# A change to a kernel

A Trainium2 kernel in Tile for eight cores. Each change is traced through the code before it is run; then its result is given, and at the end why.

## The reference

~~~python
import numpy as np
import jax
import jax.numpy as jnp
def _softmax(x, axis=-1):
    return jax.nn.softmax(x, axis=axis)
def _gelu(x):
    return jax.nn.gelu(x, approximate=True)
def _silu(x):
    return jax.nn.silu(x)
def _sigmoid(x):
    return jax.nn.sigmoid(x)
def _layernorm(x, axis=-1, eps=1e-05):
    m = jnp.mean(x, axis=axis, keepdims=True)
    v = jnp.var(x, axis=axis, keepdims=True)
    return (x - m) / jnp.sqrt(v + eps)
def _scatter_add(tgt, idx, src, axis=0):
    return tgt.at[idx].add(src)
def _segment_sum(src, seg, n):
    return jax.ops.segment_sum(src, seg, n)
kernel_name = 'mk_adj_preln_d1_adj_r2_febfc6'
def setup_float32(seed: int=0):
    np.random.seed(seed)
    _w = jnp.asarray
    def _rec_inputs():
        import jax
        import jax.numpy as jnp
        _gk = jax.random.key(0)
        x = -0.0005207 + 1.001 * jax.random.normal(jax.random.fold_in(_gk, 1), (4096, 128), jnp.float32)
        _w = (1.0 + jnp.arange(4096, dtype=jnp.float32)) ** (-0.5)
        _w = _w / _w.mean()
        _pij = jnp.clip(0.000976562 * _w[:, None] * _w[None, :], 0.0, 1.0)
        _a = jax.random.uniform(jax.random.fold_in(_gk, 2), (4096, 4096)) < _pij
        _a = jnp.logical_or(_a, jnp.eye(4096, dtype=bool))
        _af = _a.astype(jnp.float32)
        adj = _af
        return (x, adj)
    x, adj = _rec_inputs()
    def _L0_gnn_setup():
        import jax, jax.numpy as jnp
        import numpy as np
        EPS = 1e-08
        NEG = -10000000000.0
        def _l2norm(v):
            n = jnp.sqrt(jnp.sum(v * v, axis=-1, keepdims=True))
            return v / jnp.maximum(n, EPS)
        key = jax.random.key(0)
        k1, k2, k3 = jax.random.split(key, 3)
        N, M, D = (4096, 4096, 128)
        x = jax.random.normal(k1, (N, D), dtype=jnp.float32)
        y = jax.random.normal(k2, (M, D), dtype=jnp.float32)
        adj = (jax.random.uniform(k3, (N, M)) < 0.02).astype(jnp.float32)
        adj = adj.at[jnp.arange(N), jnp.arange(N) % M].set(1.0)
        return {'x': x, 'y': y, 'adj': adj}
    _L0_gnn_all = _L0_gnn_setup()
    _L0_gnn_in = {k: v for k, v in _L0_gnn_all.items() if k in ('y',)}
    del _L0_gnn_all
    return {'x': x, 'adj': adj, 'L0_gnn_y': _L0_gnn_in['y']}
def reference_float32(x, adj, L0_gnn_y):
    import jax
    import jax.numpy as jnp
    def _L0_gnn_ref(x, y, adj):
        import jax, jax.numpy as jnp
        import numpy as np
        EPS = 1e-08
        NEG = -10000000000.0
        def _l2norm(v):
            n = jnp.sqrt(jnp.sum(v * v, axis=-1, keepdims=True))
            return v / jnp.maximum(n, EPS)
        cos = _l2norm(x) @ _l2norm(y).T
        masked = cos + (1.0 - adj) * NEG
        P = jax.nn.softmax(masked, axis=-1)
        return 0.5 * (P @ y) + 0.5 * x
    h = jnp.maximum(_layernorm(x, axis=-1), 0.0)
    x = x + _L0_gnn_ref(h, L0_gnn_y, adj)
    return x
_drawn_inputs = setup_float32
def setup_float32(seed=0):
    import zlib
    import numpy as np
    out = dict(_drawn_inputs(seed))
    spreads = {}
    factors = {}
    for name, (base, spread) in spreads.items():
        noise = np.random.default_rng([zlib.crc32(name.encode()), seed]).standard_normal(out[name].shape)
        drawn = base * np.exp(spread * noise) if base else spread * noise
        out[name] = jnp.asarray(drawn.astype(out[name].dtype))
    for name, factor in factors.items():
        out[name] = (out[name] * factor).astype(out[name].dtype)
    return out
def setup_inputs():
    return {k: jnp.asarray(v).astype(jnp.bfloat16) for k, v in setup_float32(0).items()}
def reference(**inputs):
    out = reference_float32(**{k: v.astype(jnp.float32) for k, v in inputs.items()})
    return jax.tree.map(lambda v: v.astype(jnp.bfloat16), out)
~~~

## The kernel

This version passes the check below.

~~~python
import math
from concourse import mybir
from concourse.libnrt import PhysicalAddress, get_dma_mask_from_physical, logical_to_physical_core_id
from concourse.masks import make_identity
BF = mybir.dt.bfloat16
F32 = mybir.dt.float32
ALU = mybir.AluOpType
ACTF = mybir.ActivationFunctionType
N, D, R = 4096, 128, 8
Q = N // R
J = Q // 128
T = N // 128
NY = 4
TY = T // NY
LC = NY - 1
TA = 4
GROUPS = (((0, 2), (2, 2), (4, 4)), ((0, 2), (2, 2), (4, 4)))
LAST = TY
HALF = LAST // 2
STEPS = T - LAST + 2 * HALF
NA = (T - LAST) // TA
TINY = 2.0 ** -60
def input_shard_spec():
    return {
        "x": (("core_a", "core_b", "hbm"), None),
        "adj": (("core_a", "core_b", "hbm"), None),
    }
def kernel(tc, ins, outs):
    nc = tc.nc
    with (
        tc.sbuf_pool(name="const", bufs=1) as cp,
        tc.sbuf_pool(name="work", bufs=10) as wp,
        tc.psum_pool(name="ps_acc", bufs=1) as pacc,
        tc.psum_pool(name="ps_s", bufs=3) as pss,
        tc.psum_pool(name="ps_m", bufs=2) as psm,
    ):
        with tc.manual_schedule():
            body(tc, nc, ins["x"], ins["adj"], ins["L0_gnn_y"], outs[0], cp, wp, pacc, pss, psm)
def body(tc, nc, x, adj, y, out, cp, wp, pacc, pss, psm):
    x_sb = cp.tile([128, J, D], BF, name="x_sb")
    kT0 = cp.tile([128, 1, TY * 128], BF, name="kT0")
    kT12 = cp.tile([128, 1, 2 * TY * 128], BF, name="kT12")
    kT = [kT0, kT12[:, :, 0:TY * 128], kT12[:, :, TY * 128:]]
    adjT = [cp.tile([128, TA, Q], BF, name=f"adjT{c}") for c in range(NA)]
    adjH = [cp.tile([128, LAST, 256], BF, name=f"adjH{h}") for h in range(2)]
    yb = [cp.tile([128, TY, D + 1], BF, name=f"yb{c}") for c in range(NY)]
    nc.sync.dma_start(out=x_sb[:].rearrange("p (h i) d -> p h i d", h=2),
                      in_=x[:, :].rearrange("(h p i) d -> p h i d", h=2, p=128))
    def load_keys(c):
        nc.sync.dma_start_transpose(out=kT[c][:], in_=y[c * TY * 128:(c + 1) * TY * 128, :])
    def load_mask(a):
        nc.sync.dma_start_transpose(out=adjT[a][:], in_=adj[:, a * TA * 128:(a + 1) * TA * 128])
    def load_rows(g):
        k, n = LC * TY + g * h0, h0
        nc.sync.dma_start(out=yb[LC][:, g * n:g * n + n, 0:D], in_=y[k * 128:(k + n) * 128, :].rearrange("(u p) d -> p u d", p=128))
    h0 = TY // 2
    nc.vector.memset(yb[LC][:, :, D:D + 1], 2.0)
    load_keys(0)
    nc.sync.dma_start_transpose(out=kT12[:], in_=y[TY * 128:LC * TY * 128, :])
    load_mask(0)
    load_mask(1)
    load_rows(0)
    load_mask(2)
    load_rows(1)
    for a in range(3, NA):
        load_mask(a)
    for h in range(2):
        nc.sync.dma_start_transpose(out=adjH[h][:], in_=adj[h * 256:h * 256 + 256, NA * TA * 128:])
    nc.scalar.preload_act_table_set("natural_log_exp_and_others")
    zeros = cp.tile([128, Q], BF, name="zeros")
    nc.vector.memset(zeros[:], 0.0)
    every = [[cp.tile([128, n, 2, D], BF, name=f"every{h}{k}") for k, (_, n) in enumerate(GROUPS[h])] for h in range(2)]
    mine = [e[0][:, 0] for e in every]
    for e in every[0]:
        nc.vector.memset(e[:], 0.0)
    ident = cp.tile([128, 128], BF, name="ident")
    make_identity(nc, ident[:])
    ones = cp.tile([128, 1], BF, name="ones")
    nc.gpsimd.memset(ones[:], 1.0)
    mean_w = cp.tile([128, 128], BF, name="mean_w")
    nc.gpsimd.memset(mean_w[:], TINY / N)
    fall = cp.tile([128, D + 1], BF, name="fall")
    nc.gpsimd.memset(fall[:, D:D + 1], 2.0 * TINY)
    ln_half = cp.tile([128, 1], F32, name="ln_half")
    nc.gpsimd.memset(ln_half[:], -math.log(2.0))
    half = cp.tile([128, TY], F32, name="half")
    nc.gpsimd.memset(half[:], -0.5)
    for c in range(LC):
        nc.gpsimd.memset(yb[c][:, :, D:D + 1], 2.0)
    for e in every[1]:
        nc.gpsimd.memset(e[:], 0.0)
    st = cp.tile([128, J, 6], F32, name="st")
    mv = cp.tile([128, J, 2], F32, name="mv")
    veps = cp.tile([128, J], F32, name="veps")
    vs = cp.tile([128, J], F32, name="vs")
    ss = cp.tile([128, J], F32, name="ss")
    lnq = cp.tile([128, J], F32, name="lnq")
    rq = cp.tile([128, J], F32, name="rq")
    rstd = cp.tile([128, J], F32, name="rstd")
    cc = cp.tile([128, J, D], BF, name="cc")
    cs = cp.tile([128, J, D], BF, name="cs")
    qn = cp.tile([128, J, D], BF, name="qn")
    qT = cp.tile([128, 2, 128, 2], BF, name="qT")
    sq = [cp.tile([128, TY * 128], BF, name=f"sq{c}") for c in range(LC)]
    kn = cp.tile([128, TY, D], BF, name="kn")
    knT = cp.tile([128, TY, 128], BF, name="knT")
    ssn = cp.tile([128, TY], F32, name="ssn")
    lnk = cp.tile([128, 2 * TY], F32, name="lnk")
    sqn = cp.tile([128, TY, D], BF, name="sqn")
    misc = pacc.tile([128, 512], F32, name="misc")
    ssk, ymb = misc[:, 0:T], misc[:, 128:128 + D]
    kn_ps = misc[:, 256:512].bitcast(BF).rearrange("p (u k) -> p u k", k=128)
    ssm = cp.tile([128, T], F32, name="ssm")
    rk = cp.tile([128, T], F32, name="rk")
    banks = [pacc.tile([128, 512], F32, name=f"acc{h}") for h in range(2)]
    accA, accB = (b[:, 0:2 * (D + 1)].rearrange("p (i d) -> p i d", i=2) for b in banks)
    acc = [accA[:, 0], accA[:, 1], accB[:, 0], accB[:, 1]]
    base = cp.tile([128, J, D], F32, name="base")
    ysum = cp.tile([128, TA, D], F32, name="ysum")
    ysv = cp.tile([128, TA, D], BF, name="ysv")
    ysumb = cp.tile([128, D], BF, name="ysumb")
    z = cp.tile([128, J], F32, name="z")
    zd = cp.tile([128, J, 128], BF, name="zd")
    r = cp.tile([128, J], F32, name="r")
    yps, ss_, es, ps_ = {}, {}, {}, {}
    done, ahead, exped = 0, 3, 0
    def warm(n):
        w = pss.tile([128, Q], F32, name="s_ps", tag="s")
        for _ in range(n):
            nc.tensor.matmul(w[:], zeros[:, 0:128], zeros[:], start=True, stop=True)
    def square(c, eng, lo=0, hi=TY):
        s = slice(lo * 128, hi * 128)
        eng.tensor_mul(sq[c][:, s], kT[c][:, 0, s], kT[c][:, 0, s])
    def key_sums(c, lo=0, hi=TY):
        for u in range(lo, hi):
            t = c * TY + u
            nc.tensor.matmul(ssk[:, t:t + 1], sq[c][:, u * 128:(u + 1) * 128], ones[:], start=True, stop=True)
    def key_floor(c, lo=0, hi=TY):
        s = slice(c * TY + lo, c * TY + hi)
        nc.vector.tensor_scalar(ssm[:, s], ssn[:, lo:hi] if c == LC else ssk[:, s], 1e-16, None, ALU.max)
    def key_norms(c, lo=0, hi=TY):
        s = slice(c * TY + lo, c * TY + hi)
        key_floor(c, lo, hi)
        nc.gpsimd.tensor_tensor(rk[:, s], ssm[:, s], half[:, 0:hi - lo], ALU.pow)
    def late_norms(lo, hi):
        nonlocal exped
        nc.scalar.activation(lnk[:, 0:hi - lo], ssm[:, lo:hi], ACTF.Ln)
        exped += 1
        exps(exped)
        nc.scalar.activation(rk[:, lo:hi], lnk[:, 0:hi - lo], ACTF.Exp, scale=-0.5)
    def y_transpose(c, lo=0, hi=TY):
        if lo == 0:
            yps[c] = psm.tile([128, TY, 128], BF, name="yps", tag="m")
        for u in range(lo, hi):
            nc.tensor.transpose(yps[c][:, u, :], kT[c][:, 0, u * 128:(u + 1) * 128], ident[:])
    def y_evac(c, lo=0, hi=TY):
        nc.vector.tensor_copy(yb[c][:, lo:hi, 0:D], yps[c][:, lo:hi, :])
    def y_half(c, i):
        return yb[c][:, i * TA:(i + 1) * TA, 0:D]
    def sum_y(c, i):
        nc.gpsimd.tensor_add(ysum[:], ysum[:], y_half(c, i))
    def row_sums(u):
        v = yb[LC][:, u, 0:D]
        nc.vector.scalar_tensor_tensor(sqn[:, u], v, 1.0, v, ALU.mult, ALU.mult, accum_out=ssn[:, u:u + 1])
    def scale_rows(g):
        u = slice(g * h0, g * h0 + h0)
        nc.gpsimd.tensor_mul(kn[:, u], yb[LC][:, u, 0:D], rk[:, LC * TY:][:, u].unsqueeze(2).broadcast_to([128, h0, D]))
    def row_transpose(g):
        for u in range(h0):
            nc.tensor.transpose(kn_ps[:, u], kn[:, g * h0 + u, :], ident[:])
    def row_evac(g):
        nc.vector.tensor_copy(knT[:, g * h0:g * h0 + h0], kn_ps)
    warm(8)
    square(0, nc.gpsimd, 0, h0)
    def query_norm(h):
        c = slice(2 * h, 2 * h + 2)
        nc.vector.tensor_max(ss[:, c], ss[:, c], vs[:, c])
        nc.scalar.activation(lnq[:, c], ss[:, c], ACTF.Ln, scale=65536.0)
    def query_scale(h):
        c = slice(2 * h, 2 * h + 2)
        nc.scalar.activation(rq[:, c], lnq[:, c], ACTF.Exp, scale=-0.5)
    for h in range(2):
        for j in (2 * h, 2 * h + 1):
            nc.vector.bn_stats(st[:, j, :], x_sb[:, j, :])
        for j in (2 * h, 2 * h + 1):
            nc.vector.bn_aggr(mv[:, j, :], st[:, j, :])
        for j in (2 * h, 2 * h + 1):
            nc.vector.tensor_scalar(cc[:, j, :], x_sb[:, j, :], mv[:, j, 0:1], 0.0, ALU.subtract, ALU.max)
            if j < 3:
                nc.scalar.activation(cs[:, j, :], cc[:, j, :], ACTF.Square, accum_out=ss[:, j:j + 1])
        if h:
            query_norm(0)
        nc.vector.tensor_scalar(vs[:, 2 * h:2 * h + 2], mv[:, 2 * h:2 * h + 2, 1], 1e-5, 1e-16, ALU.add, ALU.mult)
    query_scale(0)
    nc.vector.scalar_tensor_tensor(cs[:, 3, :], cc[:, 3, :], 1.0, cc[:, 3, :], ALU.mult, ALU.mult, accum_out=ss[:, 3:4])
    y_transpose(0, 0, 6)
    key_sums(0, 0, h0)
    query_norm(1)
    query_scale(1)
    y_transpose(0, 6, TY)
    qps = [pss.tile([128, 2 * J, 128], BF, name="qps", tag="s") for _ in range(3)]
    key_norms(0, 0, h0)
    for j in range(J):
        nc.vector.tensor_scalar(qn[:, j, :], cc[:, j, :], rq[:, j:j + 1], None, ALU.mult)
        if j == 1:
            nc.vector.tensor_scalar_add(veps[:], mv[:, :, 1], 1e-5)
    for j in range(J):
        if j == 2:
            y_transpose(1, 0, 2)
        nc.tensor.transpose(qps[max(0, j - 1)][:, int(j == 1), :], qn[:, j, :], ident[:])
    y_transpose(1, 2, 4)
    nc.scalar.copy(yb[0][:, 0:2, 0:D], yps[0][:, 0:2, :])
    nc.scalar.activation(qT[:, 0].rearrange("d p i -> d i p"), qps[0][:, 0:2], ACTF.Copy, scale=256.0)
    for i in range(2):
        nc.vector.tensor_scalar(qT[:, 1, :, i], qps[1 + i][:, 0], 256.0, None, ALU.mult)
    square(0, nc.vector, h0, TY)
    square(1, nc.gpsimd, 0, h0)
    nc.scalar.activation(rstd[:], veps[:], ACTF.Ln)
    nc.scalar.activation(rstd[:], rstd[:], ACTF.Exp, scale=-0.5, bias=ln_half[:])
    qTf = qT[:].rearrange("d h p i -> d (h p i)")
    def unit(t):
        v = t - (T - LAST)
        return v // HALF, T - LAST + 2 * (v % HALF)
    def scores(t):
        pool, tag = (psm, "m") if t >= 6 and (t - 6) % 5 in (0, 4) else (pss, "s")
        s_ps = pool.tile([128, Q], F32, name="s_ps", tag=tag)
        if t < T - LAST:
            u = t % TY
            nc.tensor.matmul(s_ps[:], kT[t // TY][:, 0, u * 128:(u + 1) * 128], qTf, start=True, stop=True)
        else:
            h, k = unit(t)
            for m in range(2):
                nc.tensor.matmul(s_ps[:, m * 256:m * 256 + 256], knT[:, k % TY + m], qTf[:, h * 256:h * 256 + 256], start=True, stop=True)
        ss_[t] = s_ps
    def exps(t):
        es[t] = wp.tile([128, Q], BF, name="e")
        ps_[t] = wp.tile([128, 2, 128, 2], BF, name="p")
        nc.scalar.activation(es[t][:], ss_[t][:], ACTF.Exp, scale=rk[:, t:t + 1] if t < T - LAST else 1.0)
    def mask(t):
        p = ps_[t][:].rearrange("k m p i -> k m (p i)")
        if t < T - LAST:
            a = adjT[t // TA][:, t % TA].rearrange("k (m q) -> k m q", m=2)
        else:
            h, k = unit(t)
            a = adjH[h][:, k - T + LAST:k - T + LAST + 2]
        nc.vector.tensor_mul(p, es[t][:].rearrange("k (m q) -> k m q", m=2), a)
    def pv(t):
        order = [(m, i) for i in range(2) for m in range(2)] if t >= T - LAST else [(m, i) for m in range(2) for i in range(2)]
        for m, i in order:
            h, k = (m, t) if t < T - LAST else unit(t)
            if t >= T - LAST:
                k += m
            nc.tensor.matmul(acc[2 * h + i], ps_[t][:, m, :, i], yb[k // TY][:, k % TY, :],
                             start=(t == 0 and i == 0), stop=(k == T - 1), skip_group_check=True)
    def residual(j):
        nc.vector.scalar_tensor_tensor(base[:, j, :], cc[:, j, :], rstd[:, j:j + 1], x_sb[:, j, :], ALU.mult, ALU.add)
    def empty_rows():
        for h, a in enumerate((accA, accB)):
            nc.vector.tensor_scalar(z[:, 2 * h:2 * h + 2], a[:, :, D], 1e-6, None, ALU.is_lt)
    def recip(j):
        nc.vector.reciprocal(r[:, j:j + 1], acc[j][:, D:D + 1])
    def finish(j):
        nc.vector.scalar_tensor_tensor(mine[j // 2][:, j % 2], acc[j][:, 0:D], r[:, j:j + 1], base[:, j, :], ALU.mult, ALU.add)
    es[0] = wp.tile([128, Q], BF, name="e")
    ps_[0] = wp.tile([128, 2, 128, 2], BF, name="p")
    s0 = [pss.tile([128, Q], F32, name="s_ps", tag="s") for _ in range(2)]
    for h in range(2):
        nc.tensor.matmul(s0[h][:, 0:256], kT[0][:, 0, 0:128], qTf[:, h * 256:h * 256 + 256], start=True, stop=True)
        nc.scalar.activation(es[0][:, h * 256:h * 256 + 256], s0[h][:, 0:256], ACTF.Exp, scale=rk[:, 0:1])
        if not h:
            y_transpose(1, 4, TY)
    scores(1)
    key_sums(0, h0, TY)
    scores(2)
    scores(3)
    y_evac(0, 2, TY)
    key_norms(0, h0, TY)
    y_transpose(2)
    y_evac(1, 0, h0)
    square(2, nc.gpsimd, 0, h0)
    def lead(t):
        nonlocal ahead, exped
        while ahead < min(STEPS - 1, t + (4 if t in (0, 4, 5) or 24 < t < 27 else 3 if t < 4 else 5 if t < 25 else 3)):
            ahead += 1
            scores(ahead)
        while exped < min(STEPS - 1, t + 1):
            exped += 1
            exps(exped)
    for t in range(STEPS - HALF):
        lead(t)
        mask(t)
        if t == 0:
            square(1, nc.vector, h0, TY)
        if t == 1:
            y_evac(1, h0, TY)
        if t in (2, 3):
            y_evac(2, (t - 2) * h0, (t - 1) * h0)
        for u in {5: (0,), 6: (1,), 7: (2,), 8: (3,), 9: (4,), 10: (5, 6), 11: (7,)}.get(t, ()):
            row_sums(u)
        if t == 8:
            key_floor(2)
            key_floor(LC, 0, h0)
            sum_y(1, 0)
        if t == 10:
            late_norms(2 * TY, LC * TY + h0)
            scale_rows(0)
            sum_y(1, 1)
        if t == 12:
            key_floor(LC, h0, TY)
        if t == 14:
            late_norms(LC * TY + h0, T)
            scale_rows(1)
            sum_y(LC, 1)
        if t in (14, 18):
            row_transpose((t - 14) // 4)
        if t in (15, 19):
            row_evac((t - 15) // 4)
        if t == 14:
            nc.vector.tensor_add(ysv[:], y_half(2, 0), y_half(2, 1))
        if t == 17:
            nc.vector.tensor_add(ysv[:], ysv[:], y_half(LC, 0))
        if t == 18:
            nc.gpsimd.tensor_add(ysum[:], ysum[:], ysv[:])
            nc.gpsimd.tensor_add(ysum[:, 0:2], ysum[:, 0:2], ysum[:, 2:4])
            nc.gpsimd.tensor_add(ysumb[:], ysum[:, 0], ysum[:, 1])
            nc.gpsimd.tensor_mul(zd[:], ident[:].unsqueeze(1).broadcast_to([128, J, 128]), z[:].unsqueeze(2).broadcast_to([128, J, 128]))
        while done < t - (1 if t < 4 or t > 7 else 2) + 1:
            pv(done)
            done += 1
            if done == 15:
                empty_rows()
        if t == 1:
            key_sums(1)
            key_norms(1)
            square(2, nc.gpsimd, h0, TY)
            nc.gpsimd.tensor_add(ysum[:], y_half(0, 0), y_half(0, 1))
        if t == 7:
            key_sums(2)
        if t in (7, 20, 21, 22):
            residual(max(t - 19, 0))
        if t == 23:
            nc.tensor.matmul(ymb, mean_w[:], ysumb[:], start=True, stop=True)
        if t == 25:
            nc.vector.tensor_copy(fall[:, 0:D], ymb)
    def fallback(j):
        nc.tensor.matmul(acc[j], zd[:, j, :], fall[:], start=False, stop=False, skip_group_check=True)
    o = out[:, :].rearrange("(r h p i) d -> h p r i d", p=128, h=2, i=2)
    with tc.collective(replica_groups=[list(range(R))], shared_outs=[e[:, int(not k):] for ev in every for k, e in enumerate(ev)], sems=sum(map(len, GROUPS)),
                       alternate_barrier_sems=True) as cc_:
        fallback(0)
        fallback(1)
        pv(STEPS - HALF - 1)
        for t in range(STEPS - HALF, STEPS):
            lead(t)
            mask(t)
            if t == STEPS - HALF:
                fallback(2)
                fallback(3)
            if t == STEPS - HALF + 1:
                nc.vector.reciprocal(r[:, 0:2], accA[:, :, D])
            if t == STEPS - HALF + 2:
                finish(0)
            if t == STEPS - 1:
                finish(1)
            pv(t)
        recip(2)
        recip(3)
        finish(2)
        finish(3)
        for arm in tc.SwitchCoreId([mybir.EngineType.Pool, mybir.EngineType.SP], n=256):
            rank = arm.logical % R
            chip = [logical_to_physical_core_id(arm.logical - rank + i, arm.node_id_4, trn_type="TRN2") for i in range(R)]
            masks = [get_dma_mask_from_physical(p, chip[0]) for p in chip]
            sems = iter(cc_.sems)
            pieces = [(every[h][k], *g, next(sems)) for h in range(2) for k, g in enumerate(GROUPS[h])]
            if rank:
                to = PhysicalAddress.from_phys(chip[0])
                for h in range(2):
                    for e, first, n, sem in pieces[h * len(GROUPS[0]):][:len(GROUPS[h])]:
                        if first <= rank < first + n:
                            for i in range(2):
                                cc_.remote_dma(e[:, rank - first, i], mine[h][:, i], remote_sem=sem, pid=to.pnc, routing_id=to.rid,
                                               dma_engine_mask=masks[rank])
            else:
                cc_.wait_entry_barrier(synchronizes=[e[:, int(not first):] for e, first, *_ in pieces])
                for e, first, n, sem in pieces:
                    lo = int(not first)
                    cc_.wait_inc(sem, 2 * sum(m.bit_count() for m in masks[first + lo:first + n]), acquire=[e[:, lo:]])
                for h in range(2):
                    for e, first, n, sem in pieces[h * len(GROUPS[0]):][:len(GROUPS[h])]:
                        nc.sync.dma_start(out=o[h][:, first:first + n], in_=e[:])
~~~

## The check

Each version is built for the chip and then run in the instruction-level simulator with its race detector on. The run must end, and the outputs must be finite and agree with the reference within bounds. A version can fail by a data race, a semaphore race, a deadlock, NaN or inf, wrong values, a read of memory that it has not written, or a refusal by the build. The simulator fills memory that was never written with NaN and refuses most reads of bytes that still belong to an earlier tile. Tile gives a tile its slot at its first write; tiles of one tag take their slots in the order in which the code first writes them, while other ready work may be reordered; a deadlock over slots is found when the kernel is built. The race detector takes semaphore waits and drains, with what follows from them, as order. Queue order serves between TensorE's matmuls and transposes, except in the row-tile case below; on another engine it does not order a compute instruction's write after an earlier compute instruction's read, whatever the distance. It also counts as data races, when nothing orders them, two engines on one PSUM bank and 32-partition quadrant, reads included; two matmuls from different row tiles of one tiling mode into one bank and quadrant; and two Pool instructions in which different Q7 cores both read or both write the same 16 partitions, the cores being counted from each operand's start partition. A wait on an engine's compute instruction covers its earlier compute instructions. Most reads of SBUF or PSUM bytes last written under another tensor's name are refused, padding included.

## Change 1, to the kernel above

~~~diff
--- before.py
+++ after.py
@@ -31,12 +31,10 @@
         tc.sbuf_pool(name="const", bufs=1) as cp,
         tc.sbuf_pool(name="work", bufs=10) as wp,
         tc.psum_pool(name="ps_acc", bufs=1) as pacc,
-        tc.psum_pool(name="ps_s", bufs=3) as pss,
-        tc.psum_pool(name="ps_m", bufs=2) as psm,
     ):
         with tc.manual_schedule():
-            body(tc, nc, ins["x"], ins["adj"], ins["L0_gnn_y"], outs[0], cp, wp, pacc, pss, psm)
-def body(tc, nc, x, adj, y, out, cp, wp, pacc, pss, psm):
+            body(tc, nc, ins["x"], ins["adj"], ins["L0_gnn_y"], outs[0], cp, wp, pacc)
+def body(tc, nc, x, adj, y, out, cp, wp, pacc):
     x_sb = cp.tile([128, J, D], BF, name="x_sb")
     kT0 = cp.tile([128, 1, TY * 128], BF, name="kT0")
     kT12 = cp.tile([128, 1, 2 * TY * 128], BF, name="kT12")
@@ -122,12 +120,18 @@
     z = cp.tile([128, J], F32, name="z")
     zd = cp.tile([128, J, 128], BF, name="zd")
     r = cp.tile([128, J], F32, name="r")
-    yps, ss_, es, ps_ = {}, {}, {}, {}
+    yps, ss_, es, ps_, pair = {}, {}, {}, {}, {}
     done, ahead, exped = 0, 3, 0
+    sb = pacc.tile([128, 3, 512], F32, name="sb")
+    mb = pacc.tile([128, 2, 512], F32, name="mb")
+    ring = {id(sb): 1, id(mb): 0}
+    def bank(b):
+        ring[id(b)] += 1
+        return b[:, (ring[id(b)] - 1) % b.shape[1]]
     def warm(n):
-        w = pss.tile([128, Q], F32, name="s_ps", tag="s")
+        w = bank(sb)
         for _ in range(n):
-            nc.tensor.matmul(w[:], zeros[:, 0:128], zeros[:], start=True, stop=True)
+            nc.tensor.matmul(w, zeros[:, 0:128], zeros[:], start=True, stop=True)
     def square(c, eng, lo=0, hi=TY):
         s = slice(lo * 128, hi * 128)
         eng.tensor_mul(sq[c][:, s], kT[c][:, 0, s], kT[c][:, 0, s])
@@ -150,7 +154,7 @@
         nc.scalar.activation(rk[:, lo:hi], lnk[:, 0:hi - lo], ACTF.Exp, scale=-0.5)
     def y_transpose(c, lo=0, hi=TY):
         if lo == 0:
-            yps[c] = psm.tile([128, TY, 128], BF, name="yps", tag="m")
+            yps[c] = bank(mb).bitcast(BF).rearrange("p (u d) -> p u d", u=TY)
         for u in range(lo, hi):
             nc.tensor.transpose(yps[c][:, u, :], kT[c][:, 0, u * 128:(u + 1) * 128], ident[:])
     def y_evac(c, lo=0, hi=TY):
@@ -198,7 +202,7 @@
     query_norm(1)
     query_scale(1)
     y_transpose(0, 6, TY)
-    qps = [pss.tile([128, 2 * J, 128], BF, name="qps", tag="s") for _ in range(3)]
+    qps = [bank(sb).bitcast(BF).rearrange("p (u d) -> p u d", u=2 * J) for _ in range(3)]
     key_norms(0, 0, h0)
     for j in range(J):
         nc.vector.tensor_scalar(qn[:, j, :], cc[:, j, :], rq[:, j:j + 1], None, ALU.mult)
@@ -221,21 +225,32 @@
     def unit(t):
         v = t - (T - LAST)
         return v // HALF, T - LAST + 2 * (v % HALF)
+    def place(t):
+        if t < T - LAST:
+            return bank(mb if t >= 6 and (t - 6) % 5 in (0, 4) else sb)
+        b, k = {0: (mb, 0), 1: (mb, 1), 2: (sb, 0), 3: (sb, 1), 4: (mb, 0), 5: (mb, 1), 6: (sb, 2), 7: (sb, 0)}[t - T + LAST]
+        pair[t] = b
+        return b[:, k]
     def scores(t):
-        pool, tag = (psm, "m") if t >= 6 and (t - 6) % 5 in (0, 4) else (pss, "s")
-        s_ps = pool.tile([128, Q], F32, name="s_ps", tag=tag)
+        s_ps = place(t)
         if t < T - LAST:
             u = t % TY
-            nc.tensor.matmul(s_ps[:], kT[t // TY][:, 0, u * 128:(u + 1) * 128], qTf, start=True, stop=True)
+            nc.tensor.matmul(s_ps, kT[t // TY][:, 0, u * 128:(u + 1) * 128], qTf, start=True, stop=True)
         else:
             h, k = unit(t)
             for m in range(2):
                 nc.tensor.matmul(s_ps[:, m * 256:m * 256 + 256], knT[:, k % TY + m], qTf[:, h * 256:h * 256 + 256], start=True, stop=True)
         ss_[t] = s_ps
     def exps(t):
+        ps_[t] = wp.tile([128, 2, 128, 2], BF, name="p")
+        if T - LAST <= t < STEPS - 2:
+            if t % 2 == 0:
+                e2 = cp.tile([128, 2, Q], BF, name=f"e2{t}")
+                es[t], es[t + 1] = e2[:, 0], e2[:, 1]
+                nc.scalar.activation(e2[:], pair[t][:, 0:2], ACTF.Exp)
+            return
         es[t] = wp.tile([128, Q], BF, name="e")
-        ps_[t] = wp.tile([128, 2, 128, 2], BF, name="p")
-        nc.scalar.activation(es[t][:], ss_[t][:], ACTF.Exp, scale=rk[:, t:t + 1] if t < T - LAST else 1.0)
+        nc.scalar.activation(es[t][:], ss_[t], ACTF.Exp, scale=rk[:, t:t + 1] if t < T - LAST else 1.0)
     def mask(t):
         p = ps_[t][:].rearrange("k m p i -> k m (p i)")
         if t < T - LAST:
@@ -263,7 +278,7 @@
         nc.vector.scalar_tensor_tensor(mine[j // 2][:, j % 2], acc[j][:, 0:D], r[:, j:j + 1], base[:, j, :], ALU.mult, ALU.add)
     es[0] = wp.tile([128, Q], BF, name="e")
     ps_[0] = wp.tile([128, 2, 128, 2], BF, name="p")
-    s0 = [pss.tile([128, Q], F32, name="s_ps", tag="s") for _ in range(2)]
+    s0 = [bank(sb) for _ in range(2)]
     for h in range(2):
         nc.tensor.matmul(s0[h][:, 0:256], kT[0][:, 0, 0:128], qTf[:, h * 256:h * 256 + 256], start=True, stop=True)
         nc.scalar.activation(es[0][:, h * 256:h * 256 + 256], s0[h][:, 0:256], ACTF.Exp, scale=rk[:, 0:1])
~~~

### Trace

1. The diff, in order.
 - Pools `ps_s` (3 slots, tag "s") and `ps_m` (2 slots, tag "m") are removed, and `body` loses two arguments.
 - New const-PSUM tiles are `sb` [128,3,512] F32 and `mb` [128,2,512] F32, with counters `ring` starting at 1 and 0, and `bank(b)`.
 - `warm`, `y_transpose`, `qps` and `s0` take bank views.
 - `place(t)` puts t<24 on the rings and t=24..31 at fixed banks, and records `pair[t]`.
 - `exps` allocates "p" before "e". For 24<=t<30 it does one Exp per pair over two banks into a const tile `e2{t}`.

2. PSUM space. `misc`, `acc0` and `acc1` take three banks, `sb` 3 x 2 KiB and `mb` 2 x 2 KiB, so 8 banks = 16 KiB per partition, exactly the size the Trainium skill's PSUM page gives. The old pools took 3+3+2 as well. Tags default to the variable name or the given name, and `sb` and `mb` differ from `misc` and `acc*`. Each free row is 512 fp32 = 2 KiB, so a view is one bank if the tile starts on a bank; padding to a bank makes that so.

3. SBUF space. `e2` adds three tiles (t=24, 26, 28) of 2*512*2 = 2 KiB, so 6 KiB. Large residents per partition are x_sb 1, kT0 2, kT12 4, adjT 6x4=24, adjH 2x4=8, yb 4x2064 B=8.1, every 2x4=8, zeros 1, and wp 10 x (1+1)=20 KiB; the rest is under 25 KiB. The sum is near 105 KiB, far from 208.

4. Constants. T=32, TY=8, LAST=8, HALF=4, STEPS=32, NA=6. The tail is t=24..31; `unit(24)` is (0,24), `unit(27)` is (0,30), and `unit(28)` is (1,24).

5. Ring order at the start. `bank(sb)` returns index (ring-1)%3 after the increment, so with a start of 1 `warm` gets sb1. `qps` gets sb2, sb0, sb1; `s0` gets sb2, sb0; `scores(1)` sb1, `scores(2)` sb2, `scores(3)` sb0. mb: `yps0` mb0, `yps1` mb1, `yps2` mb0.

6. Is each overwrite ordered after its readers? A rotating slot formerly gave a release; now a view of one tile gives a tracked overlap. The dependency hook records RAW/WAR/WAW by access history, and bank overlap within a tensor is serialized. So `scores(1)` on sb1 waits for the evacuation of `qps[2]`, which stands earlier in the code: `nc.vector.tensor_scalar(qT[:, 1, :, i], qps[1 + i][:, 0]...)`. Every reader must precede its overwriter in code, since tracking follows code order. That is the thing to trace.

7. `s0[0]` on sb2 overwrites qps[0], read by the ACT copy into `qT[:, 0]` before it. `s0[1]` on sb0 follows the read of qps[1]. `scores(2)` on sb2 follows the exp of `s0[0]`; `scores(3)` on sb0 follows the exp of `s0[1]`. Good.

8. `yps2` on mb0: `y_transpose(2)` comes after `y_evac(0, 2, TY)` and the scalar copy of columns 0:2, so yps0 is read out. For yps1 on mb1, the next mb user is the first t>=6 with (t-6)%5 in (0,4): t=6, 10, 11, 15, 16, 20, 21. They take mb1, mb0, mb1, mb0, mb1, mb0, mb1. `scores(6)` on mb1: `lead(t)` reaches t+4 at 0, so 4; then t=1..3 gives t+3, so 4, 5, 6. At t=3, 6 is issued; `y_evac(1, h0, TY)` ran at t=1. `scores(10)` on mb0: t=5 gives 9, and t=6 gives 11. yps2 was evacuated at t=2 and 3. Both close.

9. sb for t<24 after 3 (sb0): 4→sb1, 5→sb2, 7→sb0, 8→sb1, 9→sb2, 12→sb0, 13→sb1, 14→sb2, 17→sb0, 18→sb1, 19→sb2, 22→sb0, 23→sb1. Is the earlier tile's exp issued before each? At t=6 lead issues 10 and 11 while exped reaches 6 after the 5th step, plus one. `scores(10)` reuses mb0 (yps2) and `scores(11)` reuses mb1, whose former owner 6 was exped at t=5 (exped = t+1 = 6). `scores(9)` at t=5, on sb2, replaces 5, exped at t=4. `scores(8)` on sb1 replaces 4, exped at t=3. `scores(7)` on sb0 replaces 3, exped at t=2. When is 12 issued? At t=7; it replaces 7 (exped at 6). 13 at t=8 replaces 8 (exped at 7), 14 replaces 9 at t=9 (exped at 8). 15 at t=10 replaces 10 (exped 10 at t=9). `late_norms` at t=10 exps 12 in advance. 16 replaces 11; 17 at t=12 replaces 12; 18 at t=13 replaces 13 (exped 13 at t=12). 22 at t=17 replaces 17 (exped at 16), 23 at t=18 replaces 18 (exped at 17). Good.

10. Tail banks. 24→mb0, issued at t=19 (t+5): previous mb0 owner 20. Is exp(20) issued by then? `exped` at the end of t=18 is 19, since lead advances to t+1 and `late_norms` at 14 only ran one early. In lead(19) the `while ahead` loop comes first, so `scores(24)` precedes `exps(20)`. But which bank did 20 hold? Recount mb: yps0 mb0, yps1 mb1, yps2 mb0, 6 mb1, 10 mb0, 11 mb1, 15 mb0, 16 mb1, 20 mb0, 21 mb1. So scores(20) is on mb0, written in lead(15), and scores(24) overwrites mb0 in lead(19), before exps(20) is traced.

11. Check of the bound at t=19: `t + (4 if t in (0, 4, 5) or 24 < t < 27 else 3 if t < 4 else 5 if t < 25 else 3)` gives 24. At t=18 it gives 23. `min(STEPS - 1, ...)` does not cut. So lead(19) calls `scores(24)`. At that call, exped: lead(18) ends with `exped < min(31, 19)`, so 19. Is there another advance? `late_norms` at 10 and 14 each call `exps(exped)` after one increment, so at t=10 exped goes 11→12; lead(11) needs 12, already there; at t=14, 15→16; lead(15) needs 16. From lead(16) on, exped = t+1. So 19 stands.

12. The same count for the old placement tests this. By the "m" sequence the old pool also had `scores(24)` under (24-6)%5=3, so in "s", replacing 19 there, exped at t=18. With the pool, 25 ((19)%5=4) and 26 went to "m", at t=20 and 21, replacing 20 (exped at 19) and 21. The old order therefore held and the new one moves 24 onto mb0 one trip early.

13. Consequence. `scores(24)` writes mb0 by `start=True` matmuls at code order before `nc.scalar.activation(es[20][:], ss_[20], ...)`. The tracker makes that write wait only for earlier-traced accesses, and makes exps(20) wait for scores(24). No cycle: scores(24) needs knT, whose first half `row_evac(0)` wrote at t=15. exps(20) then reads the scores of unit 24 (half 0, two key tiles), multiplied by rk[:,20], giving finite but wrong weights for key tile 20. These columns are written and under the same tile name, so no refusal and no unordered access arises.

14. Other tail banks: 25→mb1 at t=20, before exps(21), replacing 21; wrong in the same way. 26→sb0 at t=21 replaces 22, before exps(22) in that lead; wrong again. 27→sb1 at t=22 replaces 23, before exps(23); wrong. 28→mb0 at t=23, before exps(24), which runs in lead(23) after it; this clobbers 24 too.

15. Size. Key tile 20's weights become exp(rk·s') where s' is a scaled cosine already normalized by scale_rows, so near 1, and tiles 20 to 23 lose their true scores. Cosines of 128-dim vectors are small (about 0.1), so true exps are also near 1; the error in a weight is about 10%. Unit 24 is replaced by unit 28: the other query half's scores. Softmax averages over few neighbours for late rows; a weight error of some 10% on 8 or so of 32 key tiles moves the output by perhaps 1% of the residual-scaled term. Whether the bounds catch that is not printed.

16. `e2` Exp across two banks: [128,2,512] from `pair[t][:, 0:2]`. For 24 it is mb0, mb1; 26: sb0, sb1; 28: mb0, mb1. exps(24) in lead(23) reads mb1 from scores(25), written at t=20. exps(26) at t=25 reads sb0, sb1: 26 and 27 are in. exps(28) at t=27 reads 28 and 29: lead(24) gives 29. 30→sb2, 31→sb0: lead(25) gives 29 by 25+4, lead(26) 30, lead(27) stays 30 and lead(28) 31; 26 was read. Spanning two banks by ScalarE is allowed: the skill's advanced-details page permits multi-bank reads in one instruction.

17. Forecast. No build refusal, cycle or unordered access shows. The certain fault is the overwriting of scores 20 to 24 before their exps, ordered by the tracker and finite, so wrong values are expected, with doubt only over whether the check's bounds are loose enough to hide them.

Verdict before the run: it gives wrong values (chance of passing: 22 in 100).

### Result

The version gave wrong values.

~~~text
AssertionError: relative error 2.798040e-02 > 2e-2
assert 0.027980401471528086 < 0.02
~~~

## Trying a fix

Steps 10, 13 and 14 found it: in `lead`, `scores(24)` to `scores(28)` overwrite banks before `exps(20)` to `exps(24)` read them, hence the error 2.798e-02 against 2e-2. The reads must be traced first; swapping the two loops does this and keeps `place` and every lookahead.

~~~diff
--- before.py
+++ after.py
@@ -296,10 +296,10 @@
     def lead(t):
         nonlocal ahead, exped
+        while exped < min(STEPS - 1, t + 1):
+            exped += 1
+            exps(exped)
         while ahead < min(STEPS - 1, t + (4 if t in (0, 4, 5) or 24 < t < 27 else 3 if t < 4 else 5 if t < 25 else 3)):
             ahead += 1
             scores(ahead)
-        while exped < min(STEPS - 1, t + 1):
-            exped += 1
-            exps(exped)
     for t in range(STEPS - HALF):
         lead(t)
~~~

Each `exps(t + 1)` now precedes `scores(t + 5)`, so banks of 20 to 23 and the pair 24, 25 are read before reuse. Pairs at t=23, 25 and 27 find their second members issued at t=20, 22 and 24; 30 and 31 reuse banks already read. TensorE and ScalarE each keep their instruction order and memory is unchanged, so a cycle is unlikely. A hidden fault in the two-bank reads remains the main risk. Chance of passing: 92 in 100.

The patched version passed the check.

The patched version passed, though it was not run on a chip. The swap cures the fault and gives up no part of the change. No run tested one bank alone. The cause's "`exps(20)` to `exps(24)`" is not all: `exps(1)` read late too, and the same swap mends it.

## Why change 1 failed

The rule comes from the code and Tile's tracking: a write waits only for accesses traced before it, while a tile's slot is released after all its accessors, even those traced later. `sb` and `mb` are each a single tile, so reusing a bank releases nothing.

The start has the same fault. In `lead(0)` the failing version called `scores(4)`, which takes sb1, ahead of `exps(1)`, so score 1 was lost. The share of each overwrite in the error was not run.

In the first kernel each `pool.tile(...)` was its own tile, so even `scores(4)` waited for `exps(1)`. The patched version has no such release and rests on code order alone. A chip would be harmed by the failing version: the emitted order itself computes the wrong numbers.

The trace in hindsight. The forecast of the trace was right. Steps 10 and 11 decided it.

Step 9, "Good.": false for bank sb1, since `scores(4)` is traced in `lead(0)` before `exps(1)` and overwrites score 1. Step 12, "The old order therefore held": true of 24 to 26, which it counts, but not of the start, since in the old pool 4 also took the slot of 1 before `exps(1)` in code; the slot release protected it. Step 15, "8 or so of 32 key tiles": the count is 1 and 20 to 23 for all queries, plus 24 and 25 for half 0. Step 17's "scores 20 to 24" leaves out score 1.

Step 15's "perhaps 1%" was a guess; the message gives 2.8% against a bound of 2%, which settles the open doubt.

To carry over. When rotating pool tiles become banks of one long-lived tile, check for every reuse, the first trips included, that each reader of the old contents is traced before the overwriting write, since no slot release waits for later readers.
